# A change to a kernel

A Trainium2 kernel in Tile. Each change is traced through the code before it is run; then its result is given, and at the end why.

## The kernel

This version passes the check below.

~~~python
import math
from contextlib import ExitStack
import concourse.bass as bass
import concourse.tile as tile
from concourse import mybir
from concourse.masks import make_identity
from concourse._compat import with_exitstack
F32 = mybir.dt.float32
F16 = mybir.dt.float16
AF = mybir.ActivationFunctionType
OP = mybir.AluOpType
AX = mybir.AxisListType
P = 128
QR = 32
NQR = P // QR
NEG = 9000000000000000.0
EPS = 1e-5
EARLY = 3
@with_exitstack
def kernel_body(
    ctx: ExitStack,
    tc: tile.TileContext,
    x: bass.AP,
    adj: bass.AP,
    w_l0: bass.AP,
    e_l0: bass.AP,
    bias_l0: bass.AP,
    theta: bass.AP,
    bias_l1: bass.AP,
    psi_w: bass.AP,
    psi_b: bass.AP,
    phi1_w: bass.AP,
    phi1_b: bass.AP,
    phi2_w: bass.AP,
    phi2_b: bass.AP,
    q_w: bass.AP,
    k_w: bass.AP,
    v_w: bass.AP,
    out: bass.AP,
):
    nc = tc.nc
    B, N, D = x.shape
    NT = N // P
    NE = e_l0.shape[1]
    NK = NE // P
    NQ = B // 2
    const = ctx.enter_context(tc.tile_pool(name="const", bufs=1))
    xpool = ctx.enter_context(tc.tile_pool(name="xpool", bufs=NQ // 2))
    stats = ctx.enter_context(tc.tile_pool(name="stats", bufs=NQ + 2))
    psum = ctx.enter_context(tc.tile_pool(name="psum", bufs=8, space=bass.MemoryType.PSUM))
    work = ctx.enter_context(tc.tile_pool(name="work", bufs=4))
    bounce = ctx.enter_context(tc.tile_pool(name="bounce", bufs=4, space=bass.MemoryType.DRAM))
    def bank(name):
        return psum.tile([P, 512], F32, tag="bank", name=name)
    def tiles(ap):
        return ap.rearrange("p (t f) -> p t f", f=D)
    def blk(t):
        return slice(t * P, (t + 1) * P)
    def square_tile(name):
        return const.tile([P, NT, N], F32, tag="square", name=name, bufs=4)
    def crossed(ap):
        return ap.rearrange("p (a b c) -> p b a c", a=NT, b=NQR)
    def split(ap):
        return ap.rearrange("p (a b c) -> p a b c", a=NT, b=NQR)
    def load_crossed(dst, src):
        for b in range(NQR):
            nc.sync.dma_start(dst[:, b, :], src.rearrange("(a b c) w -> b a c w", a=NT, c=QR)[b])
    adj_s = square_tile("adj_s")
    adj_r = adj.rearrange("(t p) j -> p t j", p=P)
    for t in range(NT):
        nc.sync.dma_start(adj_s[:, t, :], adj_r[:, t, :])
    xt = []
    for q in range(NQ // 2):
        xt.append(xpool.tile([P, 2, NT, D], F32, tag="x", name=f"x_{q}"))
    def load_x(b):
        return nc.sync.dma_start(xt[b // 2][:, b % 2], x[b].rearrange("(t p) f -> p t f", p=P))
    def load_rows(ap, name):
        o = ap.shape[0] // P
        w = const.tile([P, o, ap.shape[1]], F32, name=name)
        nc.sync.dma_start(w, ap.rearrange("(o f) g -> f o g", f=P))
        return w
    def load_bcast(ap, name):
        w = const.tile([P, D], F32, name=name)
        nc.sync.dma_start(w, bass.AP(tensor=ap.tensor, offset=ap.offset, ap=[[0, P], [1, D]]))
        return w
    def spread(w, n):
        return w[:, None, :].to_broadcast([P, n, D])
    load_x(0)
    load_x(1)
    w0 = const.tile([P, 2, D], F32, name="w0")
    nc.sync.dma_start(w0, w_l0.rearrange("o f g -> f o g"))
    ecol = const.tile([P, NK], F32, name="ecol")
    nc.sync.dma_start(ecol, e_l0.rearrange("o (k p) -> p (o k)", p=P))
    elast = const.tile([P, 1], F32, name="elast")
    nc.sync.dma_start(elast, bass.AP(tensor=e_l0.tensor, offset=e_l0.offset + NE - 1, ap=[[0, P], [1, 1]]))
    for b in range(2, 8):
        load_x(b)
    b0 = load_bcast(bias_l0, "b0")
    qw = load_rows(q_w, "qw")[:, 0, :]
    kw = load_rows(k_w, "kw")[:, 0, :]
    for b in range(8, B // 2):
        load_x(b)
    th = load_rows(theta, "th")
    b1 = load_bcast(bias_l1, "b1")
    psi = load_rows(psi_w, "psi")[:, 0, :]
    psib = load_bcast(psi_b, "psib")
    phi1 = load_rows(phi1_w, "phi1")
    phi1b = const.tile([P, 1], F32, name="phi1b")
    nc.sync.dma_start(phi1b, phi1_b.rearrange("(p o) -> p o", o=1))
    phi2 = load_rows(phi2_w, "phi2")[:, 0, :]
    phi2b = load_bcast(phi2_b, "phi2b")
    vw = load_rows(v_w, "vw")[:, 0, :]
    prep_scope = ExitStack()
    prep = prep_scope.enter_context(tc.tile_pool(name="prep", bufs=1))
    by_source = tc.manual_schedule(engines={mybir.EngineType.PE, mybir.EngineType.DVE,
                                            mybir.EngineType.Activation, mybir.EngineType.Pool})
    by_source.__enter__()
    cols = prep.tile([P, N], F16, name="cols")
    nc.gpsimd.iota(cols, pattern=[[1, N]], base=0, channel_multiplier=0,
                   allow_small_or_imprecise_dtypes=True)
    rows = prep.tile([P, NT], F32, name="rows")
    nc.gpsimd.iota(rows, pattern=[[P, NT]], base=0, channel_multiplier=1,
                   allow_small_or_imprecise_dtypes=True)
    ident = const.tile([P, P], F32, name="ident")
    make_identity(nc, ident)
    identh = prep.tile([P, P], F16, name="identh")
    nc.gpsimd.tensor_copy(identh, ident)
    eps = const.tile([P, 1], F32, name="eps")
    nc.vector.memset(eps, EPS)
    nc.scalar.activation(prep.tile([P, 1], F32, name="roots"), eps, AF.Sqrt)
    zero = const.tile([P, 1], F32, name="zero")
    nc.vector.memset(zero, 0.0)
    ones = const.tile([P, P], F32, name="ones")
    nc.vector.memset(ones, 1.0)
    upto = prep.tile([P, NT, N], F16, name="upto")
    for t in range(NT):
        nc.vector.tensor_scalar(upto[:, t, :], cols, rows[:, t : t + 1], None, OP.is_ge)
    shift, scale = {}, {}
    def ln_stats(q, hold=False):
        st = stats.tile([P, NT, 2, 3], F32, tag="bn", name=f"bn_{q}", bufs=4)
        for k in range(NT):
            b, t = divmod(2 * k, NT)
            ins = nc.vector.bn_stats(st[:, k].rearrange("p e s -> p (e s)"),
                                     xt[q][:, b, t : t + 2, :].rearrange("p t f -> p f t"))
            if hold:
                tc.keep_in_program_order(ins)
        sd = stats.tile([P, NT, 2], F32, tag="sd", name=f"sd_{q}", bufs=4)
        nc.scalar.activation(sd, st[:, :, :, 2], AF.Sqrt, bias=eps, scale=1.0 / D)
        rs = stats.tile([P, NT, 2], F32, tag="rs", name=f"rs_{q}")
        nc.vector.reciprocal(rs, sd)
        sh = stats.tile([P, NT, 2], F32, tag="sh", name=f"sh_{q}")
        nc.vector.scalar_tensor_tensor(sh, st[:, :, :, 1], -1.0, rs, OP.mult, OP.mult)
        shift[q] = sh.rearrange("p k e -> p (k e)")
        scale[q] = rs.rearrange("p k e -> p (k e)")
    def normed(q, on_act=True):
        h = work.tile([P, 2, NT, D], F32, tag="h", name=f"h_{q}", bufs=3)
        for b in range(2):
            for t in range(NT):
                i = b * NT + t
                if on_act:
                    nc.scalar.activation(h[:, b, t, :], xt[q][:, b, t, :], AF.Relu,
                                         bias=shift[q][:, i : i + 1], scale=scale[q][:, i : i + 1])
                else:
                    nc.vector.tensor_scalar(h[:, b, t, :], xt[q][:, b, t, :], scale[q][:, i : i + 1],
                                            shift[q][:, i : i + 1], OP.mult, OP.add)
            if not on_act:
                nc.scalar.activation(h[:, b], h[:, b], AF.Relu)
        return h
    def feature_major(name):
        return work.tile([P, NQR, 2, P], F32, tag="hT", name=name, bufs=4)
    def transposed_by_pe(h, name):
        hT = feature_major(name)
        for b in range(2):
            p = bank(f"p_{name}_{b}")
            for t in range(NT):
                nc.tensor.transpose(p[:, blk(t)], h[:, b, t, :], ident)
            nc.scalar.copy(hT[:, :, b, :].rearrange("p b (a c) -> p b a c", c=QR), crossed(p))
        return hT
    def transposed(h, name):
        hb = late.tile([P, NQR, 2, NT, QR], F32, tag="hb", name=f"hb_{name}", bufs=2)
        for b in range(2):
            nc.vector.transpose(hb[:, :, b].rearrange("p j t r -> p t j r"),
                                h[:, b].rearrange("p t (j c) -> p t j c", c=QR))
        d = bounce.tile([NQR, QR, NQR, 2 * P], F32, tag="d", name=f"d_{name}")
        for i in range(NQR):
            nc.sync.dma_start(d[:, :, i, :].rearrange("j c e -> c j e"),
                              hb[i * QR : (i + 1) * QR].rearrange("c j b t r -> c j (b t r)"))
        hT = feature_major(name)
        nc.sync.dma_start(hT.rearrange("p i b n -> p (i b n)"), d.rearrange("j c i e -> (j c) (i e)"))
        return hT
    H = N // 2
    sums = {}
    def sum_steps(mat, name, eng=nc.gpsimd):
        a11, a12 = mat[:, 0:2, 0:H], mat[:, 2:4, 0:H]
        a21, a22 = mat[:, 0:2, H:N], mat[:, 2:4, H:N]
        extra = const.tile([P, 3, 2, H], F32, tag="sums", name=f"sums_{name}", bufs=3)
        s2, s3, s4 = extra[:, 0], extra[:, 1], extra[:, 2]
        sums[name] = {1: a11, 2: a12, 3: s4, 4: a22, 5: a21, 6: s2, 7: s3}
        for out, op, p, q in ((s3, OP.subtract, a11, a21), (a21, OP.add, a21, a22),
                              (s2, OP.subtract, a21, a11), (s4, OP.subtract, a12, s2)):
            tc.keep_in_program_order(eng.tensor_tensor(out, p, q, op))
            yield
    def right_blocks(half, name, engs):
        t = work.tile([P, 4, 2, D], F32, tag="rt", name=f"rt_{name}", bufs=2)
        b11, b12, b21, b22 = half(0, 0), half(0, 1), half(1, 0), half(1, 1)
        engs[0].tensor_sub(t[:, 0], b12, b11)
        engs[1].tensor_sub(t[:, 1], b22, t[:, 0])
        engs[2].tensor_sub(t[:, 2], b22, b12)
        engs[3].tensor_sub(t[:, 3], b21, t[:, 1])
        return {1: b11, 2: b21, 3: b22, 4: t[:, 3], 5: t[:, 0], 6: t[:, 1], 7: t[:, 2]}
    ORDER = ((1, "a", True), (6, "c", True), (5, "d", True), (7, "c", False), (2, "a", False),
             (4, "c", False), (3, "d", False))
    def products(name, form, left, right, evict):
        banks = {}
        for k, g, first in ORDER:
            if first:
                banks[g] = bank(f"p_{name}_{g}")
            form(banks[g], left[k], right[k], first)
            evict(k, banks[g])
            yield
    def by_feature(p, a, b, first):
        for k in range(2):
            nc.tensor.matmul(p[:, :H], b[:, k, :], a[:, k, :], start=(first and k == 0),
                             stop=(k == 1), skip_group_check=True)
    def by_token(p, a, b, first):
        for i in range(2):
            for k in range(2):
                nc.tensor.matmul(p[:, i * D : (i + 1) * D], a[:, k, blk(i)], b[:, k, :],
                                 start=(first and i == 0 and k == 0), stop=(k == 1),
                                 skip_group_check=True)
    def mixed(name, left, right, dst):
        m1 = work.tile([P, 3, H], F32, tag="u", name=f"u_{name}", bufs=2)
        def evict(k, p):
            p = p[:, :H]
            if k == 1:
                nc.scalar.copy(m1[:, 0], p)
            elif k == 6:
                nc.vector.tensor_add(m1[:, 1], p, m1[:, 0])
            elif k == 7:
                nc.vector.tensor_add(m1[:, 2], p, m1[:, 0])
            elif k == 5:
                return
            elif k == 2:
                nc.scalar.copy(dst[:, 0, :H], p)
            elif k == 4:
                nc.vector.tensor_add(dst[:, 0, H:], p, m1[:, 0])
            elif k == 3:
                nc.vector.tensor_add(dst[:, 1, :H], p, m1[:, 1])
        def evict2(k, p):
            evict(k, p)
            if k == 5:
                held.append(p)
            if k == 7:
                nc.vector.tensor_add(dst[:, 1, H:], held[0][:, :H], m1[:, 2])
        held = []
        return products(name, by_feature, left, right, evict2)
    def at(hT, b):
        return lambda t: hT[:, t, b, :]
    def columns(xT):
        return lambda t: xT[:, blk(t)]
    def projected(name, *terms):
        p = bank(name)
        for t in range(NT):
            for i, (hT, w) in enumerate(terms):
                nc.tensor.matmul(p[:, blk(t)], hT(t), w, start=(i == 0),
                                 stop=(i == len(terms) - 1))
        return tiles(p)
    def right_of(q):
        g = early[q][1]
        return right_blocks(lambda J, b: g[:, 2 * J : 2 * J + 2, b, :], f"g_{q}", [nc.gpsimd] * 4)
    def pair_tile(name):
        return work.tile([P, 2 * N + 2 * NT], F32, tag="pair", name=name, bufs=5)[:, : 2 * N]
    early = {}
    def layer0_first(q):
        ln_stats(q, hold=q in (2, 3, 4))
        yield
        h = normed(q)
        yield
        hT = (transposed_by_pe if q < EARLY else transposed)(h, f"hT0_{q}")
        yield
        if q >= EARLY:
            yield
        g = pair_tile(f"g_{q}").rearrange("p (t b f) -> p t b f", t=NT, b=2)
        for b in range(2):
            pg = projected(f"p_g_{q}_{b}", (at(hT, b), w0[:, 1, :]))
            nc.scalar.copy(g[:, :, b, :], pg)
        early[q] = hT, g
    def transpose_square(src, dst, name):
        for j in range(NT):
            p = bank(f"p_{name}_{j}")
            for i in range(NT):
                nc.tensor.transpose(p[:, blk(i)], src[:, i, blk(j)], ident)
            nc.scalar.copy(dst[:, j, :], p)
    adjT = prep.tile([P, NT, N], F32, name="adjT")
    cheb = square_tile("cheb")
    def cheb_rows(i):
        p = bank(f"p_cheb_{i}")
        for t in range(NT):
            nc.tensor.matmul(p, adjT[:, t, blk(i)], adj_s[:, t, :], start=(t == 0), stop=(t == NT - 1))
        nc.scalar.mul(cheb[:, i, :], p, 2.0)
        nc.gpsimd.tensor_sub(cheb[:, i, blk(i)], cheb[:, i, blk(i)], ident)
    first = {q: layer0_first(q) for q in range(NQ)}
    m = prep.tile([P, NT, N], F16, name="m")
    rc = prep.tile([P, NT], F32, name="rc")
    for t in range(NT):
        nc.vector.tensor_scalar(m[:, t, :], adj_s[:, t, :], 0.0, None, OP.is_gt, OP.add,
                                accum_out=rc[:, t : t + 1])
    rch = prep.tile([P, NT], F16, name="rch")
    nc.vector.tensor_copy(rch, rc)
    att = square_tile("att")
    for t in range(NT):
        nc.gpsimd.tensor_scalar(att[:, t, :], m[:, t, :], -1.0, -NEG, OP.add, OP.mult)
    pt = [bank(f"p_adjT_{j}") for j in range(NT)]
    for t in range(NT):
        for j in range(NT):
            nc.tensor.transpose(pt[j][:, blk(t)], adj_s[:, t, blk(j)], ident)
    for j in range(NT):
        nc.scalar.copy(adjT[:, j, :], pt[j])
    adjT_d = bounce.tile([N, N], F32, tag="adjT", name="adjT_d", bufs=1)
    nc.sync.dma_start(adjT_d.rearrange("(t p) w -> p t w", p=P), adjT)
    pi = bank("p_incl")
    for t in range(NT):
        for s in range(t + 1):
            nc.tensor.matmul(pi[:, t : t + 1], upto[:, s, blk(t)], rch[:, s : s + 1],
                             start=(s == 0), stop=(s == t))
    pc = bank("p_count")
    for t in range(NT):
        nc.tensor.matmul(pc, rch[:, t : t + 1].to_broadcast([P, P]), upto[:, t, :],
                         start=(t == 0), stop=(t == NT - 1))
    incl = prep.tile([P, NT], F32, name="incl")
    nc.vector.tensor_copy(incl, pi[:, :NT])
    before = prep.tile([P, NT], F32, name="before")
    nc.vector.tensor_sub(before, incl, rc)
    befh = prep.tile([P, NT], F16, name="befh")
    nc.vector.tensor_scalar(befh, before, float(NE), None, OP.min)
    cheb_rows(0)
    of_row = prep.tile([P, NT, NE], F16, name="of_row")
    pb = bank("p_before")
    pg = [bank(f"p_row_{kk}") for kk in range(NK)]
    for t in range(NT):
        s = prep.tile([P, NE], F16, tag="lt", name=f"lt_{t}", bufs=2)
        nc.vector.tensor_scalar(s, cols[:, :NE], incl[:, t : t + 1], None, OP.is_lt)
        nc.vector.scalar_tensor_tensor(of_row[:, t, :], cols[:, :NE], before[:, t : t + 1], s,
                                       OP.is_ge, OP.mult)
        for kk in range(NK):
            nc.tensor.matmul(pg[kk], of_row[:, t, blk(kk)], m[:, t, :], start=(t == 0), stop=(t == NT - 1))
    for kk in range(NK):
        for t in range(NT):
            nc.tensor.matmul(pb[:, kk : kk + 1], of_row[:, t, blk(kk)], befh[:, t : t + 1],
                             start=(t == 0), stop=(t == NT - 1))
    row_of = prep.tile([P, NK], F32, name="row_of")
    col_of = prep.tile([P, NK], F32, name="col_of")
    at_row = prep.tile([P, NK, N], F32, name="at_row")
    at_rowh = prep.tile([P, NK, N], F16, name="at_rowh")
    at_col = prep.tile([P, NK, N], F32, name="at_col")
    at_colh = prep.tile([P, NK, N], F16, name="at_colh")
    ecoln = prep.tile([P, NK], F32, name="ecoln")
    nc.vector.tensor_scalar(ecoln, ecol, -1.0, None, OP.mult)
    elastn = prep.tile([P, 1], F32, name="elastn")
    nc.vector.tensor_scalar(elastn, elast, -1.0, None, OP.mult)
    for kk in range(NK):
        s = prep.tile([P, N], F16, tag="scr", name=f"scr_r{kk}", bufs=2)
        nc.vector.tensor_scalar(s, pc, rows[:, kk : kk + 1], None, OP.is_le, OP.add,
                                accum_out=row_of[:, kk : kk + 1])
    bk = prep.tile([P, NK], F32, name="bk")
    nc.vector.tensor_copy(bk, pb[:, :NK])
    for kk in range(NK):
        w = prep.tile([P, N], F32, tag="scan", name=f"scan_{kk}", bufs=1)
        nc.vector.tensor_tensor_scan(w, pg[kk], zero.to_broadcast([P, N]), bk[:, kk : kk + 1], OP.add, OP.add)
        s = prep.tile([P, N], F16, tag="scr", name=f"scr_c{kk}", bufs=2)
        nc.vector.tensor_scalar(s, w, rows[:, kk : kk + 1], None, OP.is_le, OP.add,
                                accum_out=col_of[:, kk : kk + 1])
    for kk in range(NK):
        nc.vector.tensor_scalar(at_rowh[:, kk, :], cols, row_of[:, kk : kk + 1], None, OP.is_equal)
        nc.vector.tensor_scalar(at_colh[:, kk, :], cols, col_of[:, kk : kk + 1], -1.0, OP.is_equal, OP.mult)
    for kk in range(NK):
        nc.vector.tensor_scalar(at_row[:, kk, :], cols, row_of[:, kk : kk + 1], None, OP.is_equal)
        nc.vector.tensor_scalar(at_col[:, kk, :], cols, col_of[:, kk : kk + 1],
                                ecoln[:, kk : kk + 1], OP.is_equal, OP.mult)
    cheb_rows(1)
    next(first[0])
    next(first[0])
    diag = prep.tile([P, NT, P], F32, name="diag")
    least = prep.tile([P, NT], F32, name="least")
    total = prep.tile([P, NT], F32, name="total")
    scores = {}
    def score_rows(t):
        ph = bank(f"p_first_{t}")
        for kk in range(NK):
            nc.tensor.matmul(ph, at_rowh[:, kk, blk(t)], at_colh[:, kk, :], start=(kk == 0), stop=False)
        nc.tensor.matmul(ph, identh, m[:, t, :], start=False, stop=True)
        pv = bank(f"p_val_{t}")
        for kk in range(NK):
            nc.tensor.matmul(pv, at_row[:, kk, blk(t)], at_col[:, kk, :], start=(kk == 0), stop=(kk == NK - 1))
        scores[t] = ph, pv
    def softmax_rows(t):
        ph, pv = scores[t]
        u = prep.tile([P, N], F32, tag="u", name=f"u_{t}", bufs=2)
        nc.vector.scalar_tensor_tensor(u, ph, elastn, att[:, t, :], OP.mult, OP.add)
        nc.vector.tensor_add(u, pv, u)
        nc.vector.tensor_reduce(least[:, t : t + 1], u, axis=AX.X, op=OP.min)
        nc.scalar.activation(u, u, AF.Exp, bias=least[:, t : t + 1], scale=-1.0,
                             accum_out=total[:, t : t + 1])
        return u
    def scaled_rows(t, u):
        nc.vector.reciprocal(total[:, t : t + 1], total[:, t : t + 1])
        nc.scalar.mul(split(att[:, t, :]), crossed(u), total[:, t : t + 1])
        own = split(att[:, t, :])[:, :, t, :]
        d = diag[:, t, :].rearrange("p (b c) -> p b c", c=QR)
        nc.gpsimd.tensor_mul(d, own, ident.rearrange("p (b c) -> p b c", c=QR))
        nc.gpsimd.tensor_sub(own, own, d)
    score_rows(0)
    score_rows(1)
    u = softmax_rows(0)
    next(first[0])
    score_rows(2)
    for t in range(1, NT):
        un = softmax_rows(t)
        scaled_rows(t - 1, u)
        u = un
        if t == 1:
            score_rows(3)
            next(first[0], None)
            rights = {0: right_of(0)}
            cheb_rows(2)
    scaled_rows(NT - 1, u)
    attT = square_tile("attT")
    transpose_square(att, attT, "attT")
    cheb_rows(3)
    next(first[1])
    for _ in sum_steps(attT, "att", nc.vector):
        pass
    adiag = const.tile([P, N], F32, name="adiag")
    p = bank("p_adiag")
    for t in range(NT):
        nc.tensor.matmul(p[:, blk(t)], ones, diag[:, t, :], start=True, stop=True)
    nc.scalar.copy(adiag, p)
    next(first[1])
    by_source.__exit__(None, None, None)
    th12 = const.tile([P, 2, D], F32, name="th12")
    nc.gpsimd.tensor_add(th12, th[:, 1:3, :], th[:, 3:5, :])
    p = bank("p_qk_t")
    nc.tensor.transpose(p[:, blk(0)], qw, ident)
    nc.tensor.transpose(p[:, blk(1)], kw, ident)
    qkT = prep.tile([P, 2, D], F32, name="qkT")
    nc.scalar.copy(qkT, tiles(p)[:, :2, :])
    p = bank("p_qk")
    nc.tensor.matmul(p[:, :D], qkT[:, 0, :], qkT[:, 1, :], start=True, stop=True)
    qk = const.tile([P, D], F32, name="qk")
    nc.scalar.copy(qk, p[:, :D])
    prep_scope.close()
    late = ctx.enter_context(tc.tile_pool(name="late", bufs=4))
    for q in range(NQ // 2, NQ):
        xt.append(late.tile([P, 2, NT, D], F32, tag="x", name=f"x_{q}", bufs=NQ // 2))
    def straight(hT, b, scale, name):
        s = late.tile([P, N], F32, tag="hs", name=name, bufs=2)
        src = hT[:, :, b, :].rearrange("p b (a c) -> p a b c", c=QR)
        if scale is None:
            nc.gpsimd.tensor_copy(split(s), src)
        else:
            nc.gpsimd.tensor_mul(split(s), src, split(scale))
        return s
    def loads(q):
        for b in (2 * q, 2 * q + 1):
            tc.keep_in_program_order(load_x(b))
        yield
    def layer0(q):
        hT = early[q][0]
        hd = [straight(hT, b, adiag, f"hd_{q}_{b}") for b in range(2)]
        x11 = xt[q][:, 0, 0:2, :]
        nc.gpsimd.tensor_add(x11, x11, spread(b0, 2))
        right = rights.pop(q, None) or right_of(q)
        yield
        def x_of(I, b):
            return xt[q][:, b, 2 * I : 2 * I + 2, :]
        def diagonal(p, I, b, first):
            for i in range(2):
                nc.tensor.matmul(p[:, i * D : (i + 1) * D], hd[b][:, blk(2 * I + i)], w0[:, 0, :],
                                 start=(first and i == 0), stop=True, skip_group_check=True)
        u = work.tile([P, 3, 2, D], F32, tag="u", name=f"u_l0_{q}", bufs=2)
        held = {}
        def evict(k, p):
            pv = p[:, :H].rearrange("p (i f) -> p i f", i=2)
            if k == 1:
                nc.vector.tensor_add(u[:, 0], pv, spread(b0, 2))
                nc.gpsimd.tensor_add(x_of(1, 0), x_of(1, 0), u[:, 0])
            elif k == 6:
                nc.vector.tensor_add(u[:, 1], pv, u[:, 0])
                nc.gpsimd.tensor_add(x_of(0, 1), x_of(0, 1), u[:, 1])
            elif k == 5:
                held["d"] = pv
            elif k == 7:
                nc.vector.tensor_add(u[:, 2], pv, u[:, 0])
                nc.vector.tensor_add(u[:, 2], held["d"], u[:, 2])
                nc.gpsimd.tensor_add(x_of(1, 1), x_of(1, 1), u[:, 2])
            elif k == 2:
                diagonal(p, 0, 0, False)
                nc.vector.tensor_add(x_of(0, 0), pv, x_of(0, 0))
            elif k == 4:
                diagonal(p, 1, 0, False)
                nc.vector.tensor_add(x_of(1, 0), pv, x_of(1, 0))
            elif k == 3:
                diagonal(p, 0, 1, False)
                nc.vector.tensor_add(x_of(0, 1), pv, x_of(0, 1))
        for _ in products(f"l0_{q}", by_token, sums["att"], right, evict):
            pass
        p = bank(f"p_l0_{q}_e")
        diagonal(p, 1, 1, True)
        nc.vector.tensor_add(x_of(1, 1), p[:, :H].rearrange("p (i f) -> p i f", i=2), x_of(1, 1))
        ln_stats(q)
    def layer1(q):
        h = normed(q)
        yield
        hT = transposed(h, f"hT1_{q}")
        right = right_blocks(lambda J, b: h[:, b, 2 * J : 2 * J + 2, :], f"h_{q}", [nc.gpsimd] * 4)
        yield
        x1T = pair_tile(f"x1T_{q}").rearrange("p (b w) -> p b w", b=2)
        x2T = pair_tile(f"x2T_{q}").rearrange("p (b w) -> p b w", b=2)
        mixes = (mixed(f"x1T_{q}", sums["adj"], right, x1T), mixed(f"x2T_{q}", sums["cheb"], right, x2T))
        for _ in zip(*mixes):
            pass
        hs = [straight(hT, b, None, f"hs_{q}_{b}") for b in range(2)]
        yield
        for b in range(2):
            po = projected(f"p_l1_{q}_{b}", (columns(hs[b]), th[:, 0, :]), (columns(x1T[:, b]), th12[:, 0, :]),
                           (columns(x2T[:, b]), th12[:, 1, :]))
            y = late.tile([P, NT, D], F32, tag="y", name=f"y1_{q}_{b}", bufs=2)
            nc.vector.tensor_add(y, po, spread(b1, NT))
            nc.vector.scalar_tensor_tensor(xt[q][:, b], y, 0.0, xt[q][:, b], OP.max, OP.add)
        ln_stats(q)
    def layer2(q):
        h = normed(q)
        yield
        hT = transposed(h, f"hT2_{q}")
        yield
        yield
        feat = []
        for b in range(2):
            pf = projected(f"p_feat_{q}_{b}", (at(hT, b), psi))
            feat.append(late.tile([P, NT, D], F32, tag="y", name=f"feat_{q}_{b}", bufs=2))
            nc.vector.tensor_add(feat[b], pf, spread(psib, NT))
            nc.scalar.activation(feat[b], feat[b], AF.Relu)
        yield
        right = right_blocks(lambda J, b: feat[b][:, 2 * J : 2 * J + 2, :], f"feat_{q}", [nc.gpsimd] * 4)
        msgT = pair_tile(f"msgT_{q}").rearrange("p (b w) -> p b w", b=2)
        for _ in mixed(f"msgT_{q}", sums["sq"], right, msgT):
            pass
        nc.gpsimd.tensor_add(xt[q], xt[q], phi2b[:, None, None, :].to_broadcast([P, 2, NT, D]))
        yield
        h1T = pair_tile(f"h1T_{q}").rearrange("p (b w) -> p b w", b=2)
        for b in range(2):
            ph = bank(f"p_phi1_{q}_{b}")
            nc.tensor.matmul(ph, phi1[:, 1, :], hT[:, :, b, :], start=True, stop=False)
            nc.tensor.matmul(ph, phi1[:, 0, :], msgT[:, b], start=False, stop=True)
            nc.scalar.activation(crossed(h1T[:, b]), split(ph), AF.Relu, bias=phi1b)
        yield
        for b in range(2):
            po = projected(f"p_l2_{q}_{b}", (columns(h1T[:, b]), phi2))
            nc.vector.tensor_add(xt[q][:, b], po, xt[q][:, b])
        ln_stats(q)
    def layer3(q):
        h = normed(q, on_act=False)
        yield
        hT = transposed(h, f"hT3_{q}")
        yield
        yield
        for b in range(2):
            pp = bank(f"p_qkh_{q}_{b}")
            nc.tensor.matmul(pp, qk, hT[:, :, b, :], start=True, stop=True)
            both = work.tile([P, 2 * N + 2 * NT], F32, tag="pair", name=f"qkh_hv_{q}_{b}", bufs=5)
            qkh = both[:, :N]
            nc.vector.tensor_copy(crossed(qkh), split(pp))
            pv = projected(f"p_hv_{q}_{b}", (at(hT, b), vw))
            hv = both[:, N : N + NT * (D + 1)].rearrange("p (t f) -> p t f", f=D + 1)
            nc.gpsimd.memset(hv[:, :, D : D + 1], 1.0)
            nc.vector.tensor_copy(hv[:, :, :D], pv)
            yield
            ex = square_tile(f"ex_{q}_{b}")
            for t in range(NT):
                ps = bank(f"p_score_{q}_{b}_{t}")
                nc.tensor.matmul(ps, hT[:, t, b, :], qkh, start=True, stop=True)
                nc.scalar.activation(ex[:, t, :], ps, AF.Tanh, scale=1.0 / (8.0 * math.sqrt(D)))
            for t in range(NT):
                nc.scalar.activation(ex[:, t, :], ex[:, t, :], AF.Exp, scale=8.0)
                eng = nc.gpsimd if t % 2 else nc.vector
                eng.tensor_mul(ex[:, t, :], ex[:, t, :], adjTx[0][:, t, :])
            yield
            rsum = stats.tile([P, NT], F32, tag="rsum", name=f"rsum_{q}_{b}", bufs=4)
            for i0 in range(0, NT, 2):
                po = bank(f"p_av_{q}_{b}_{i0}").rearrange("p (i f) -> p i f", i=2)
                for i in range(2):
                    for t in range(NT):
                        nc.tensor.matmul(po[:, i, : D + 1], ex[:, t, blk(i0 + i)], hv[:, t, :],
                                         start=(t == 0), stop=(t == NT - 1))
                nc.vector.reciprocal(rsum[:, i0 : i0 + 2], po[:, :, D])
                for i in range(2):
                    xi = xt[q][:, b, i0 + i, :]
                    nc.vector.scalar_tensor_tensor(xi, po[:, i, :D], rsum[:, i0 + i : i0 + i + 1], xi,
                                                   OP.mult, OP.add)
            nc.sync.dma_start(out[2 * q + b].rearrange("(t p) f -> p t f", p=P), xt[q][:, b])
    adjTx = []
    def square():
        sq = square_tile("sq")
        load_crossed(sq, adj)
        adjTx.append(square_tile("adjTx"))
        load_crossed(adjTx[0], adjT_d)
        yield
        for i in range(NT):
            s = late.tile([P, N], F32, tag="hs", name=f"sq_{i}", bufs=2)
            nc.gpsimd.tensor_mul(split(s), crossed(sq[:, i, :]), crossed(sq[:, i, :]))
            nc.gpsimd.tensor_copy(sq[:, i, :], s)
        yield from sum_steps(sq, "sq")
    def late_sums():
        for name, mat in (("adj", adj_s), ("cheb", cheb)):
            yield from sum_steps(mat, name)
    next(first[2])
    next(first[3])
    waiting = [[layer0(q)] for q in range(NQ)]
    next(waiting[0][0])
    for q in range(NQ // 2, NQ):
        waiting[q - NQ // 2].append(loads(q))
    for q in range(1, NQ):
        waiting[max(q - 4, 0)].append(first[q])
    waiting[3].append(late_sums())
    waiting += [[layer1(q)] for q in range(NQ)]
    waiting[NQ + 6].append(square())
    for layer in (layer2, layer3):
        waiting += [[layer(q)] for q in range(NQ)]
    active = []
    while waiting or active:
        if waiting:
            active += waiting.pop(0)
        active = [g for g in active if next(g, active) is not active]
_INS = [
    "x", "adj", "L0_gnn_W", "L0_gnn_e", "L0_gnn_bias", "L1_gnn_Theta1", "L1_gnn_bias",
    "L2_gnn_psi_w", "L2_gnn_psi_b", "L2_gnn_phi1_w", "L2_gnn_phi1_b", "L2_gnn_phi2_w",
    "L2_gnn_phi2_b", "L3_gnn_q", "L3_gnn_k", "L3_gnn_v",
]
_OUTS = [((32, 512, 128), "float32")]
def kernel(**inputs):
    import numpy as _np
    import concourse.bacc as _bacc
    import concourse.tile as _tile
    from concourse import mybir as _mybir
    from concourse.bass_utils import run_bass_kernel_spmd as _run
    nc = _bacc.Bacc("TRN2", target_bir_lowering=False, num_devices=1)
    arrays, args = {}, []
    for name in _INS:
        a = _np.ascontiguousarray(inputs[name])
        arrays[f"in_{name}_dram"] = a
        args.append(nc.dram_tensor(f"in_{name}_dram", a.shape, _mybir.dt.from_np(a.dtype), kind="ExternalInput").ap())
    for i, (shape, dtype) in enumerate(_OUTS):
        dt = _mybir.dt.from_np(_np.dtype(dtype))
        args.append(nc.dram_tensor(f"out_{i}_dram", shape, dt, kind="ExternalOutput").ap())
    with _tile.TileContext(nc) as tc:
        kernel_body(tc, *args)
    r = _run(nc, [arrays], core_ids=[0])
    got = tuple(r.results[0][f"out_{i}_dram"] for i in range(len(_OUTS)))
    return got[0]
~~~

## The check

Each version is built for the chip and then run in the instruction-level simulator with its race detector on. The run must end, and the outputs must be finite and agree with the reference within bounds. A version can fail by a data race, a semaphore race, a deadlock, NaN or inf, wrong values, a read of memory that it has not written, or a refusal by the build. The simulator fills memory that was never written with NaN and refuses most reads of bytes that still belong to an earlier tile. Tile gives a tile its slot at its first write; tiles of one tag take their slots in the order in which the code first writes them, while other ready work may be reordered; a deadlock over slots is found when the kernel is built. The race detector takes semaphore waits and drains, with what follows from them, as order. Queue order serves between TensorE's matmuls and transposes, except in the row-tile case below; on another engine it does not order a compute instruction's write after an earlier compute instruction's read, whatever the distance. It also counts as data races, when nothing orders them, two engines on one PSUM bank and 32-partition quadrant, reads included; two matmuls from different row tiles of one tiling mode into one bank and quadrant; and two Pool instructions in which different Q7 cores both read or both write the same 16 partitions, the cores being counted from each operand's start partition. A wait on an engine's compute instruction covers its earlier compute instructions. Most reads of SBUF or PSUM bytes last written under another tensor's name are refused, padding included.

## Change 1, to the kernel above

~~~diff
--- before.py
+++ after.py
@@ -137,6 +137,9 @@
         nc.vector.tensor_scalar(upto[:, t, :], cols, rows[:, t : t + 1], None, OP.is_ge)
     shift, scale = {}, {}
     def ln_stats(q, hold=False):
+        for _ in stats_steps(q, hold):
+            pass
+    def stats_steps(q, hold=False):
         st = stats.tile([P, NT, 2, 3], F32, tag="bn", name=f"bn_{q}", bufs=4)
         for k in range(NT):
             b, t = divmod(2 * k, NT)
@@ -144,38 +147,53 @@
                                      xt[q][:, b, t : t + 2, :].rearrange("p t f -> p f t"))
             if hold:
                 tc.keep_in_program_order(ins)
+        yield
         sd = stats.tile([P, NT, 2], F32, tag="sd", name=f"sd_{q}", bufs=4)
         nc.scalar.activation(sd, st[:, :, :, 2], AF.Sqrt, bias=eps, scale=1.0 / D)
+        yield
         rs = stats.tile([P, NT, 2], F32, tag="rs", name=f"rs_{q}")
         nc.vector.reciprocal(rs, sd)
         sh = stats.tile([P, NT, 2], F32, tag="sh", name=f"sh_{q}")
         nc.vector.scalar_tensor_tensor(sh, st[:, :, :, 1], -1.0, rs, OP.mult, OP.mult)
         shift[q] = sh.rearrange("p k e -> p (k e)")
         scale[q] = rs.rearrange("p k e -> p (k e)")
-    def normed(q, on_act=True):
-        h = work.tile([P, 2, NT, D], F32, tag="h", name=f"h_{q}", bufs=3)
+    def normed_tile(q):
+        return work.tile([P, 2, NT, D], F32, tag="h", name=f"h_{q}", bufs=3)
+    def normed_steps(q, h):
         for b in range(2):
             for t in range(NT):
                 i = b * NT + t
-                if on_act:
-                    nc.scalar.activation(h[:, b, t, :], xt[q][:, b, t, :], AF.Relu,
-                                         bias=shift[q][:, i : i + 1], scale=scale[q][:, i : i + 1])
-                else:
-                    nc.vector.tensor_scalar(h[:, b, t, :], xt[q][:, b, t, :], scale[q][:, i : i + 1],
-                                            shift[q][:, i : i + 1], OP.mult, OP.add)
-            if not on_act:
-                nc.scalar.activation(h[:, b], h[:, b], AF.Relu)
+                nc.scalar.activation(h[:, b, t, :], xt[q][:, b, t, :], AF.Relu,
+                                     bias=shift[q][:, i : i + 1], scale=scale[q][:, i : i + 1])
+                yield
+    def normed(q, on_act=True):
+        h = normed_tile(q)
+        if on_act:
+            for _ in normed_steps(q, h):
+                pass
+            return h
+        for b in range(2):
+            for t in range(NT):
+                i = b * NT + t
+                nc.vector.tensor_scalar(h[:, b, t, :], xt[q][:, b, t, :], scale[q][:, i : i + 1],
+                                        shift[q][:, i : i + 1], OP.mult, OP.add)
+            nc.scalar.activation(h[:, b], h[:, b], AF.Relu)
         return h
     def feature_major(name):
         return work.tile([P, NQR, 2, P], F32, tag="hT", name=name, bufs=4)
     def transposed_by_pe(h, name):
         hT = feature_major(name)
-        for b in range(2):
-            p = bank(f"p_{name}_{b}")
+        for _ in pe_steps(h, name, hT):
+            pass
+        return hT
+    def pe_steps(h, name, hT):
+        ps = [bank(f"p_{name}_{b}") for b in range(2)]
+        for b in range(2):
             for t in range(NT):
-                nc.tensor.transpose(p[:, blk(t)], h[:, b, t, :], ident)
+                nc.tensor.transpose(ps[b][:, blk(t)], h[:, b, t, :], ident)
+        yield
+        for b, p in enumerate(ps):
             nc.scalar.copy(hT[:, :, b, :].rearrange("p b (a c) -> p b a c", c=QR), crossed(p))
-        return hT
     def transposed(h, name):
         hb = late.tile([P, NQR, 2, NT, QR], F32, tag="hb", name=f"hb_{name}", bufs=2)
         for b in range(2):
@@ -194,10 +212,10 @@
         a11, a12 = mat[:, 0:2, 0:H], mat[:, 2:4, 0:H]
         a21, a22 = mat[:, 0:2, H:N], mat[:, 2:4, H:N]
         extra = const.tile([P, 3, 2, H], F32, tag="sums", name=f"sums_{name}", bufs=3)
-        s2, s3, s4 = extra[:, 0], extra[:, 1], extra[:, 2]
-        sums[name] = {1: a11, 2: a12, 3: s4, 4: a22, 5: a21, 6: s2, 7: s3}
-        for out, op, p, q in ((s3, OP.subtract, a11, a21), (a21, OP.add, a21, a22),
-                              (s2, OP.subtract, a21, a11), (s4, OP.subtract, a12, s2)):
+        s1, s2, s4 = extra[:, 0], extra[:, 1], extra[:, 2]
+        sums[name] = {1: a11, 2: a12, 3: s4, 4: a22, 5: s1, 6: s2, 7: a21}
+        for out, op, p, q in ((s1, OP.add, a21, a22), (s2, OP.subtract, s1, a11),
+                              (a21, OP.subtract, a11, a21), (s4, OP.subtract, a12, s2)):
             tc.keep_in_program_order(eng.tensor_tensor(out, p, q, op))
             yield
     def right_blocks(half, name, engs):
@@ -272,34 +290,39 @@
         return work.tile([P, 2 * N + 2 * NT], F32, tag="pair", name=name, bufs=5)[:, : 2 * N]
     early = {}
     def layer0_first(q):
-        ln_stats(q, hold=q in (2, 3, 4))
-        yield
+        if q >= 4:
+            ln_stats(q)
+            yield
         h = normed(q)
         yield
         hT = (transposed_by_pe if q < EARLY else transposed)(h, f"hT0_{q}")
         yield
         if q >= EARLY:
             yield
+        for _ in project_steps(q, hT):
+            pass
+    def project_steps(q, hT):
         g = pair_tile(f"g_{q}").rearrange("p (t b f) -> p t b f", t=NT, b=2)
-        for b in range(2):
-            pg = projected(f"p_g_{q}_{b}", (at(hT, b), w0[:, 1, :]))
-            nc.scalar.copy(g[:, :, b, :], pg)
+        pg = [projected(f"p_g_{q}_{b}", (at(hT, b), w0[:, 1, :])) for b in range(2)]
+        yield
+        for b in range(2):
+            nc.scalar.copy(g[:, :, b, :], pg[b])
         early[q] = hT, g
-    def transpose_square(src, dst, name):
+    def transpose_rows(banks, src, t):
         for j in range(NT):
-            p = bank(f"p_{name}_{j}")
-            for i in range(NT):
-                nc.tensor.transpose(p[:, blk(i)], src[:, i, blk(j)], ident)
-            nc.scalar.copy(dst[:, j, :], p)
+            nc.tensor.transpose(banks[j][:, blk(t)], src[:, t, blk(j)], ident)
     adjT = prep.tile([P, NT, N], F32, name="adjT")
     cheb = square_tile("cheb")
     def cheb_rows(i):
         p = bank(f"p_cheb_{i}")
         for t in range(NT):
+            if t == 2:
+                yield
             nc.tensor.matmul(p, adjT[:, t, blk(i)], adj_s[:, t, :], start=(t == 0), stop=(t == NT - 1))
+        yield
         nc.scalar.mul(cheb[:, i, :], p, 2.0)
         nc.gpsimd.tensor_sub(cheb[:, i, blk(i)], cheb[:, i, blk(i)], ident)
-    first = {q: layer0_first(q) for q in range(NQ)}
+    first = {q: layer0_first(q) for q in range(2, NQ)}
     m = prep.tile([P, NT, N], F16, name="m")
     rc = prep.tile([P, NT], F32, name="rc")
     for t in range(NT):
@@ -312,8 +335,7 @@
         nc.gpsimd.tensor_scalar(att[:, t, :], m[:, t, :], -1.0, -NEG, OP.add, OP.mult)
     pt = [bank(f"p_adjT_{j}") for j in range(NT)]
     for t in range(NT):
-        for j in range(NT):
-            nc.tensor.transpose(pt[j][:, blk(t)], adj_s[:, t, blk(j)], ident)
+        transpose_rows(pt, adj_s, t)
     for j in range(NT):
         nc.scalar.copy(adjT[:, j, :], pt[j])
     adjT_d = bounce.tile([N, N], F32, tag="adjT", name="adjT_d", bufs=1)
@@ -333,7 +355,8 @@
     nc.vector.tensor_sub(before, incl, rc)
     befh = prep.tile([P, NT], F16, name="befh")
     nc.vector.tensor_scalar(befh, before, float(NE), None, OP.min)
-    cheb_rows(0)
+    pieces = [cheb_rows(i) for i in range(NT)]
+    next(pieces[0])
     of_row = prep.tile([P, NT, NE], F16, name="of_row")
     pb = bank("p_before")
     pg = [bank(f"p_row_{kk}") for kk in range(NK)]
@@ -348,6 +371,7 @@
         for t in range(NT):
             nc.tensor.matmul(pb[:, kk : kk + 1], of_row[:, t, blk(kk)], befh[:, t : t + 1],
                              start=(t == 0), stop=(t == NT - 1))
+    next(pieces[0])
     row_of = prep.tile([P, NK], F32, name="row_of")
     col_of = prep.tile([P, NK], F32, name="col_of")
     at_row = prep.tile([P, NK, N], F32, name="at_row")
@@ -362,6 +386,9 @@
         s = prep.tile([P, N], F16, tag="scr", name=f"scr_r{kk}", bufs=2)
         nc.vector.tensor_scalar(s, pc, rows[:, kk : kk + 1], None, OP.is_le, OP.add,
                                 accum_out=row_of[:, kk : kk + 1])
+    ln = [stats_steps(q) for q in range(4)]
+    next(ln[0])
+    next(ln[0])
     bk = prep.tile([P, NK], F32, name="bk")
     nc.vector.tensor_copy(bk, pb[:, :NK])
     for kk in range(NK):
@@ -370,6 +397,20 @@
         s = prep.tile([P, N], F16, tag="scr", name=f"scr_c{kk}", bufs=2)
         nc.vector.tensor_scalar(s, w, rows[:, kk : kk + 1], None, OP.is_le, OP.add,
                                 accum_out=col_of[:, kk : kk + 1])
+        next(ln[0], None)
+    h = {q: normed_tile(q) for q in range(2)}
+    hT = {q: feature_major(f"hT0_{q}") for q in range(2)}
+    normal = [normed_steps(q, h[q]) for q in range(2)]
+    turned = [pe_steps(h[q], f"hT0_{q}", hT[q]) for q in range(2)]
+    project = [project_steps(q, hT[q]) for q in range(2)]
+    next(pieces[0], None)
+    for _ in normal[0]:
+        pass
+    next(pieces[1])
+    next(pieces[1])
+    next(pieces[1], None)
+    next(turned[0])
+    next(turned[0], None)
     for kk in range(NK):
         nc.vector.tensor_scalar(at_rowh[:, kk, :], cols, row_of[:, kk : kk + 1], None, OP.is_equal)
         nc.vector.tensor_scalar(at_colh[:, kk, :], cols, col_of[:, kk : kk + 1], -1.0, OP.is_equal, OP.mult)
@@ -377,9 +418,9 @@
         nc.vector.tensor_scalar(at_row[:, kk, :], cols, row_of[:, kk : kk + 1], None, OP.is_equal)
         nc.vector.tensor_scalar(at_col[:, kk, :], cols, col_of[:, kk : kk + 1],
                                 ecoln[:, kk : kk + 1], OP.is_equal, OP.mult)
-    cheb_rows(1)
-    next(first[0])
-    next(first[0])
+    next(ln[1])
+    next(ln[1])
+    nc.scalar.activation(prep.tile([P, 1], F32, name="powers"), eps, AF.Exp)
     diag = prep.tile([P, NT, P], F32, name="diag")
     least = prep.tile([P, NT], F32, name="least")
     total = prep.tile([P, NT], F32, name="total")
@@ -395,7 +436,7 @@
         scores[t] = ph, pv
     def softmax_rows(t):
         ph, pv = scores[t]
-        u = prep.tile([P, N], F32, tag="u", name=f"u_{t}", bufs=2)
+        u = prep.tile([P, N], F32, tag="u", name=f"u_{t}", bufs=NT)
         nc.vector.scalar_tensor_tensor(u, ph, elastn, att[:, t, :], OP.mult, OP.add)
         nc.vector.tensor_add(u, pv, u)
         nc.vector.tensor_reduce(least[:, t : t + 1], u, axis=AX.X, op=OP.min)
@@ -409,25 +450,34 @@
         d = diag[:, t, :].rearrange("p (b c) -> p b c", c=QR)
         nc.gpsimd.tensor_mul(d, own, ident.rearrange("p (b c) -> p b c", c=QR))
         nc.gpsimd.tensor_sub(own, own, d)
-    score_rows(0)
-    score_rows(1)
-    u = softmax_rows(0)
-    next(first[0])
-    score_rows(2)
-    for t in range(1, NT):
-        un = softmax_rows(t)
-        scaled_rows(t - 1, u)
-        u = un
-        if t == 1:
-            score_rows(3)
-            next(first[0], None)
-            rights = {0: right_of(0)}
-            cheb_rows(2)
-    scaled_rows(NT - 1, u)
+    for t in range(NT):
+        score_rows(t)
+    next(project[0])
+    next(turned[1])
     attT = square_tile("attT")
-    transpose_square(att, attT, "attT")
-    cheb_rows(3)
-    next(first[1])
+    pt = [bank(f"p_attT_{j}") for j in range(NT)]
+    us = []
+    for t in range(NT):
+        if t == NT - 1:
+            next(project[0], None)
+        us.append(softmax_rows(t))
+        if t == 0:
+            next(ln[1], None)
+        else:
+            scaled_rows(t - 1, us[t - 1])
+            transpose_rows(pt, att, t - 1)
+        for _ in range(3):
+            next(normal[1], None)
+    scaled_rows(NT - 1, us[-1])
+    transpose_rows(pt, att, NT - 1)
+    next(turned[1], None)
+    rights = {0: right_of(0)}
+    next(project[1])
+    for q in (2, 3):
+        next(ln[q])
+    for j in range(NT):
+        (nc.vector.tensor_copy if j % 2 else nc.scalar.copy)(attT[:, j, :], pt[j])
+    next(project[1], None)
     for _ in sum_steps(attT, "att", nc.vector):
         pass
     adiag = const.tile([P, N], F32, name="adiag")
@@ -435,7 +485,12 @@
     for t in range(NT):
         nc.tensor.matmul(p[:, blk(t)], ones, diag[:, t, :], start=True, stop=True)
     nc.scalar.copy(adiag, p)
-    next(first[1])
+    for q in (2, 3):
+        next(ln[q])
+        next(ln[q], None)
+    for i in (2, 3):
+        for _ in pieces[i]:
+            pass
     by_source.__exit__(None, None, None)
     th12 = const.tile([P, 2, D], F32, name="th12")
     nc.gpsimd.tensor_add(th12, th[:, 1:3, :], th[:, 3:5, :])
@@ -613,13 +668,11 @@
     def late_sums():
         for name, mat in (("adj", adj_s), ("cheb", cheb)):
             yield from sum_steps(mat, name)
-    next(first[2])
-    next(first[3])
     waiting = [[layer0(q)] for q in range(NQ)]
     next(waiting[0][0])
     for q in range(NQ // 2, NQ):
         waiting[q - NQ // 2].append(loads(q))
-    for q in range(1, NQ):
+    for q in range(2, NQ):
         waiting[max(q - 4, 0)].append(first[q])
     waiting[3].append(late_sums())
     waiting += [[layer1(q)] for q in range(NQ)]
~~~

### Trace

1. The hunks, in order.
 - `ln_stats` becomes a driver over `stats_steps(q, hold)`, which has two yields. Tags "bn", "sd", "rs" and "sh" are unchanged.
 - `normed` is split into `normed_tile` (tag "h", bufs=3) and `normed_steps`, one ScalarE activation per yield.
 - `transposed_by_pe` is built on `pe_steps`: eight transposes into two banks, a yield, then two copies.
 - `sum_steps`: S1 goes to `extra`, S3 goes over a21.
 - `layer0_first` drops the stats for q<4, and `project_steps` splits matmuls from copies.
 - `transpose_square` becomes `transpose_rows(banks, src, t)`.
 - `cheb_rows` becomes a generator, and `first` covers 2..15.
 - The preparation part interleaves `pieces`, `ln`, `normal`, `turned` and `project` by `next`.
 - "u" in prep goes to bufs=NT, and four `score_rows` come first.
 - A new softmax loop transposes att as it goes; two attT copies go to VectorE.
 - The tail runs `ln[2]`, `ln[3]` and `pieces[2..3]`. `next(first[2])` and `next(first[3])` go, and `waiting` takes first from q=2.

2. `sum_steps`. Before: s3=a11-a21, a21=a21+a22, s2=a21-a11, s4=a12-s2, with 5→S1, 6→S2, 7→S3. After: `s1`=a21+a22, `s2`=s1-a11, a21=a11-a21, `s4`=a12-s2, with `5: s1, 6: s2, 7: a21`. S1 reads a21 before the third entry overwrites it, and s2 takes s1 rather than a21. The seven left operands are the same.

3. `stats_steps` for q=0: the first next issues bn_stats, the second the Sqrt. `next(ln[0], None)` in the first kk trip issues the reciprocal and shift; a second trip finds the generator spent. `normal[0]` is drained afterwards, so `shift[0]` and `scale[0]` exist. For q=1: two nexts before the "powers" activation, and the third at t == 0. For q=2,3: one next before the attT copies, two after adiag. "bn" and "sd" have four slots for four tiles.

4. `cheb_rows`: matmuls t=0,1, yield, t=2,3, yield, evacuation. `pieces[0]` gets three nexts, `pieces[1]` three, and `pieces[2]` and `pieces[3]` are drained. All evacuate. `adj_s` is altered only by `late_sums`, much later.

5. PSUM slots, tag "bank", 8 slots. Can the new order of first writes close a cycle? `score_rows(0..3)` first-writes 2×4 = 8 banks. `project[0]` wants two more and gets them when `softmax_rows(0)` on VectorE has read p_first_0 and p_val_0. `turned[1]` wants two, freed by `softmax_rows(1)`. p_attT_0..3 want four, freed by rows 2 and 3. The VectorE work of the softmax rows needs score banks, att, and ScalarE results such as total, none of which needs a later TensorE product. The copy of project[0], placed before row 3, needs only row 0's release. "u" has NT=4 slots, so row 3's u takes no old slot. For banks alone the chain advances.

6. The q=0 chain: `for _ in normal[0]` writes all eight [P,128] blocks of h_0 (b=0..1, t=0..3). `next(turned[0])` transposes them and `next(turned[0], None)` copies into hT0_0. `next(project[0])` reads hT0_0. Each producer precedes its reader.

7. The q=1 chain in the same manner. Where is h_1 written? `h = {q: normed_tile(q) for q in range(2)}` only makes the tile. `normal = [normed_steps(q, h[q]) ...]` only makes generators; nothing runs until `next`. Nexts on `normal[1]`: only `for _ in range(3): next(normal[1], None)` inside the softmax loop. Trip t=0 writes blocks 0-2, t=1 blocks 3-5, t=2 blocks 6-7, and t=3 nothing.

8. Where is h_1 read? `pe_steps` before its yield issues `nc.tensor.transpose(ps[b][:, blk(t)], h[:, b, t, :], ident)` eight times. The first next on `turned[1]` stands directly after `next(project[0])`, before `attT = square_tile("attT")` and before the softmax loop. The later `next(turned[1], None)` does only the copies. So all eight transposes are traced ahead of all eight activations writing their source.

9. Could dependency tracking repair the order? Tracking follows the traced accesses: at the transposes h_1 has no writer, so there is no read-after-write edge. The later activations get a write-after-read edge, behind the transposes. `by_source` moreover keeps TensorE and ScalarE in source order. Could another write reach those bytes under the name h_1? `normed(1)` is called only by `layer1` and later layers, making fresh tiles, and `first` no longer holds q=1. No line closes this.

10. Consequence: h_1 is a second tile of tag "h" with three slots, so its bytes carry no written h_1 data at the read. The transposes take unwritten memory; in the simulator that is NaN, or bytes of another tile. How the builder treats a tile read before its first write gives it a slot is not in the printed lines: it could refuse, or leave TensorE waiting on ScalarE. Were the run to continue, the contents would flow through hT0_1 and `project[1]` into g_1 and `layer0(1)`.

11. Remaining places. `rights = {0: right_of(0)}` follows `next(project[0], None)` at t=3, which sets `early[0]`. `early[1]` is set before the attT sums. The attT copies on VectorE read PSUM and write SBUF as F32, which is legal. The Trainium skill's PSUM page wants engines kept off one bank and quadrant at once; each attT bank has a single reader after its transposes. `first[2]` and `first[3]` find shift and scale set by the tail's nexts. Prep grows by 2×2 KiB for "u" per partition; the whole total cannot be formed because NK is not printed.

12. Weighing. The arithmetic, the stats order and the bank rotation hold. The fault in steps 7 to 9 is certain on every schedule: TensorE reads all of h_1 before any instruction has written it. It should surface as a read of never-written memory, ahead of any NaN in the output. A build-time stop over the slotless tile is the lesser alternative.

Verdict before the run: it reads memory that it has not written, or goes out of bounds (chance of passing: 3 in 100).

### Result

The version produced NaN or inf.

~~~text
NonfiniteError: p_hT0_1_0_387 has 65536 nan elements, 100%
~~~

## Trying a fix

Steps 7 to 9 found this fault: the message's p_hT0_1_0 is the first bank of `turned[1]`, and its 65536 NaN elements are all 128 × 512, as unwritten h_1 gives. The transposes must follow the drained `normal[1]`; after the softmax loop, it is.

~~~diff
--- before.py
+++ after.py
@@ -454,5 +454,4 @@
         score_rows(t)
     next(project[0])
-    next(turned[1])
     attT = square_tile("attT")
     pt = [bank(f"p_attT_{j}") for j in range(NT)]
@@ -469,4 +468,5 @@
         for _ in range(3):
             next(normal[1], None)
+    next(turned[1])
     scaled_rows(NT - 1, us[-1])
     transpose_rows(pt, att, NT - 1)
~~~

All eight blocks of h_1 are now traced by trip t=2, before their transposes, and the copies still precede `project[1]`. The bank order changes: project[0] takes row 0's two slots, attT those of rows 1 and 2, `turned[1]` those of row 3, and project[1] reuses project[0]'s, copied out in trip 3. No cycle appears. A fault hidden later in the run is the remaining risk; the space total is unchanged. Chance of passing: 88 in 100.

The patched version passed the check.

The run confirms that the moved `next(turned[1])` cures the fault, and that the new bank order builds and finishes without deadlock or race; the patched version was not run on a chip. The move adds the read after its writes; in TensorE's source order it also puts these transposes behind those of the first three rows of att. It gives up issuing these transposes ahead of the softmax loop; the rest of the change stays. The twin `turned[0]` already follows the drained `normal[0]` and needs no mending.

## Why change 1 failed

The deciding rule comes from the code's order and the check as stated: a generator issues nothing until it is advanced, and a read traced before its writer does not wait for that writer. Before the change, `layer0_first` called `normed(q)` whole before the transposes, in one generator.

A chip would be harmed too (not run): TensorE would transpose stale SBUF bytes, and layer 0 of that pair would be wrong.

The trace in hindsight. The cause was reached. Steps 7 and 8 decided it, and step 9 ruled out another writer.

The class named in step 12 and in the verdict, a read of never-written memory, was not the one reported: the run gave NaN or inf.

The recount agrees: activations 3+3+2+0 = 8 against eight earlier transposes, and the 8 score banks fill the pool before `project[0]` asks for two. In the patched version `turned[1]` asks for its two after the four of attT.

Steps 10 and 12 guessed how the read would surface. The result settles this: the program was built and ran, and the unwritten bytes appeared as NaN in the PSUM bank rather than as a refused read, a build refusal or a wait for ever. Step 11 left the space total open, as `NK` is not printed; the patched version's pass shows that it fits.

To carry over. When a change splits work into generators advanced by separate `next` calls, list for each tile which `next` issues its writes and which issues its reads, and check that the bytes each read takes are written before it; making the tile and the generator writes nothing.
